# A change to a kernel

A Trainium2 kernel in Tile for eight cores. Each change is traced through the code before it is run; then its result is given, and at the end why.

## The inputs

From the reference program:

~~~python
kernel_name = 'mk_sandwich_d1_jaxref_r4_0585ee'
~~~

The reference program's inputs, by name, type and shape, before any split over the cores:

~~~text
L0_attn_x: bfloat16 [4, 1024, 256]
L0_attn_Wq: bfloat16 [256, 256]
L0_attn_bq: bfloat16 [256]
L0_attn_Wk: bfloat16 [256, 256]
L0_attn_bk: bfloat16 [256]
L0_attn_Wv: bfloat16 [256, 256]
L0_attn_bv: bfloat16 [256]
L0_attn_W1: bfloat16 [256, 256]
L0_attn_b1: bfloat16 [256]
L0_attn_W2: bfloat16 [1024, 256]
L0_attn_b2: bfloat16 [1024]
L0_attn_W3: bfloat16 [256, 1024]
L0_attn_b3: bfloat16 [256]
L0_ffn_Wq: bfloat16 [256, 256]
L0_ffn_Wk: bfloat16 [256, 256]
L0_ffn_Wv: bfloat16 [256, 256]
L0_ffn_Wo: bfloat16 [256, 256]
L0_ffn_g1: bfloat16 [256]
L0_ffn_b1: bfloat16 [256]
L0_ffn_g2: bfloat16 [256]
L0_ffn_b2: bfloat16 [256]
L0_ffn_Wg: bfloat16 [256, 8]
L0_ffn_W1: bfloat16 [8, 256, 128]
L0_ffn_W2: bfloat16 [8, 128, 256]
~~~

## The kernel

This version passes the check below. Parts that the changes do not touch are left out, as marked.

~~~python
import math
from contextlib import ExitStack
import concourse.bass as bass
from concourse import mybir
from concourse.kernels.custom_comms.operand import DstId, remote_transfer
from concourse.libnrt import (
    TRN2_NUM_CORES_PER_NODE,
    PhysicalAddress,
    get_dma_mask_from_physical,
    logical_to_physical_core_id,
)
from concourse.masks import make_identity
A = mybir.ActivationFunctionType
ALU = mybir.AluOpType
AX = mybir.AxisListType
F32 = mybir.dt.float32
BF = mybir.dt.bfloat16
NODE = TRN2_NUM_CORES_PER_NODE
EPS = 1e-5
LN_SCALE = 65536.0
def input_shard_spec():
    return {"L0_attn_x": ("core_a", None, None)}
# ... lines 23 to 40 left out
def kernel(tc, ins, outs):
    nc = tc.nc
    P = 128
    EN = mybir.EngineType
# ... lines 45 to 48 left out
    const = st.enter_context(tc.tile_pool(name="const", bufs=1))
    wk = st.enter_context(tc.tile_pool(name="wk", bufs=2))
    wb = st.enter_context(tc.tile_pool(name="wb", bufs=1))
    ptp = st.enter_context(tc.tile_pool(name="ptp", bufs=4))
    pss = st.enter_context(tc.tile_pool(name="pss", bufs=2, space=bass.MemoryType.PSUM))
    pso = st.enter_context(tc.tile_pool(name="pso", bufs=1, space=bass.MemoryType.PSUM))
    psg = st.enter_context(tc.tile_pool(name="psg", bufs=3, space=bass.MemoryType.PSUM))
    D, S, G, Y = nc.vector, nc.scalar, nc.gpsimd, nc.sync
    cols = [0]
    class T:
        @staticmethod
        def matmul(o, lhsT, rhs, **kw):
            n = 1
            for v in o.shape[1:]:
                n *= v
            cols[0] += n * lhsT.shape[0] // P
            return nc.tensor.matmul(o, lhsT=lhsT, rhs=rhs, **kw)
        @staticmethod
        def transpose(o, i, idn):
            cols[0] += i.shape[0]
            return nc.tensor.transpose(o, i, idn)
    st.enter_context(tc.manual_schedule())
    S.preload_act_table_set("natural_log_exp_and_others")
    X = ins["L0_attn_x"]
    NT = 1024
    xb = [const.tile([P, 8, 256], BF, name=f"x{b}") for b in range(2)]
    xo = [const.tile([P, 2, 256], BF, name=f"xo{b}") for b in range(2)]
    def load_x(b, h):
        Y.dma_start(
            out=xb[b][:, 4 * h : 4 * h + 4, :].rearrange("p (q t) d -> p q t d", t=2),
            in_=X[b, 512 * h : 512 * h + 512].rearrange("(q p t) d -> p q t d", p=P, t=2),
        )
    def wload(name, src, shape, eng=Y):
        t = const.tile(shape, BF, name=name)
        eng.dma_start(out=t[:], in_=src)
        return t
    def rows(k):
        return ins[k][:, :].rearrange("(o p) i -> p o i", p=P)
    ident = const.tile([P, P], BF, name="ident")
    make_identity(nc, ident[:])
    for t in range(4):
        Y.dma_start(
            out=xb[0][:, 2 * t : 2 * t + 2, :], in_=X[0, 256 * t : 256 * t + 256].rearrange("(p t) d -> p t d", t=2)
        )
    VEC = [
# ... lines 94 to 96 left out
    vrow = const.tile([24, P], BF, name="vrow")
# ... lines 98 to 107 left out
    w31 = wload("w31", rows("L0_attn_W3"), [P, 2, 1024])
    b3row = wload("b3row", ins["L0_attn_b3"][None, :], [1, 256])
    pid = nc.partition_id()
    quarter = pid % 4
    for b in range(2):
        Y.dma_start(
            out=xo[b][:], in_=X[b, bass.ds(quarter * 256, 256), :].rearrange("(p t) d -> p t d", t=2)
        )
    load_x(1, 0)
# ... lines 117 to 122 left out
    w1e = const.tile([P, 2, 8, 128], BF, name="w1e")
# ... lines 124 to 127 left out
    w2e = wload("w2e", ins["L0_ffn_W2"][:, :, :].rearrange("e p d -> p e d"), [P, 8, 256])
    ones = const.tile([P, 256], BF, name="ones")
    D.memset(ones[:], 1.0)
    epsb = const.tile([P, 3], F32, name="epsb")
    D.memset(epsb[:, 0:1], EPS)
    D.memset(epsb[:, 1:2], EPS * EPS)
    D.memset(epsb[:, 2:3], 0.5 * math.log(LN_SCALE))
    sel = const.tile([8, 8, P], BF, name="sel")
    D.tensor_copy(sel[:], ident[0:8, 0:8].unsqueeze(2).to_broadcast([8, 8, P]))
    identf = const.tile([P, P], F32, name="identf")
    D.tensor_copy(identf[:], ident[:])
    pmask = const.tile([P, 4], F32, name="pmask")
    D.tensor_reduce(
        out=pmask[:], in_=ident[:].rearrange("p (j e d) -> p e j d", e=4, d=16), axis=AX.XY, op=ALU.add
    )
    xna = [const.tile([P, 8, 258], BF, name=f"xna{b}") for b in range(2)]
    kt2 = [const.tile([P, 2, NT], BF, name=f"kt2_{b}") for b in range(2)]
    q2 = [const.tile([P, 2, 4, 256], BF, name=f"q2_{b}") for b in range(2)]
    va = [const.tile([P, 8, 16, 32], BF, name=f"va{b}") for b in range(2)]
    zr = [const.tile([P, 3, 2, 256], BF, name=f"zr{b}") for b in range(2)]
    zo = [const.tile([P, 2, 256], BF, name=f"zo{b}") for b in range(2)]
    gath = const.tile([P, 8, 2, 2, 256], BF, name="gath")
    u1 = [const.tile([P, 2, 256], F32, name=f"u1_{b}") for b in range(2)]
    nb1 = [const.tile([P, 2], F32, name=f"nb1_{b}") for b in range(2)]
    mx1 = [const.tile([P, 2], F32, name=f"mx1_{b}") for b in range(2)]
    rx1 = [const.tile([P, 2], F32, name=f"rx1_{b}") for b in range(2)]
    x2 = [const.tile([P, 2, 256], F32, name=f"x2_{b}") for b in range(2)]
    fin = [const.tile([P, 2, 256], BF, name=f"fin{b}") for b in range(2)]
    onT = [const.tile([P, 2, 256], BF, name=f"onT{b}") for b in range(2)]
    rd2 = [const.tile([P, 2, 16], F32, name=f"rd2_{b}") for b in range(2)]
    for b in range(2):
        D.memset(xna[b][:, :, 256:258], 1.0)
    def g_ps(shape, dt=F32):
        return psg.tile(shape, dt, name="g")
    def transp(dst, src, idn=None):
        T.transpose(dst, src, ident[:] if idn is None else idn)
    def rstd_of(dst, var, scale, bias_col):
        S.activation(dst, var, A.Ln, scale=scale, bias=epsb[:, bias_col : bias_col + 1])
        S.activation(dst, dst, A.Exp, scale=-0.5)
    def stats(src, mv):
        s6 = wk.tile([P, 6], F32, name="s6")
        D.bn_stats(s6[:], src)
        D.bn_aggr(mv, s6[:])
    def neg_prod(dst, a, b):
        D.scalar_tensor_tensor(out=dst, in0=a, scalar=-1.0, in1=b, op0=ALU.mult, op1=ALU.mult)
    def d_apply(dst, src, mean, rstd):
        D.tensor_scalar(out=dst, in0=src, scalar1=mean, scalar2=rstd, op0=ALU.subtract, op1=ALU.mult)
    W = {}
    vec = const.tile([P, 24], F32, name="vec")
    vecb = const.tile([P, 24], BF, name="vecb")
    def vcol(k, i):
        return vec[:, voff[k] + i : voff[k] + i + 1]
    def vcolb(k, i):
        return vecb[:, voff[k] + i : voff[k] + i + 1]
    def prep_vec():
        vps = g_ps([P, 24], BF)
        transp(vps[:], vrow[:], ident[0:24, 0:24])
        D.tensor_copy(vec[:], vps[:])
        D.tensor_copy(vecb[:], vps[:])
    def warm(n):
        ps = pso.tile([P, 256], F32, name="o")
        for _ in range(n):
            T.matmul(ps[:], lhsT=ones[:, 0:128], rhs=ones[:], start=True, stop=True)
    def warm_g(n):
        ps = g_ps([P, 256])
        while n > 0:
            w = min(n, 256)
            T.matmul(ps[:, 0:w], lhsT=ones[:, 0:128], rhs=ones[:, 0:w], start=True, stop=True)
            n -= w
    def copy_on(eng, dst, src):
        (S.copy if eng is S else D.tensor_copy)(dst, src)
    def wT_gen(name, blocks, shape, engs):
        dst = const.tile(shape, BF, name=name)
        W[name] = dst
        flat = dst[:].rearrange("p a b -> p (a b)")
        for n, s in enumerate(range(0, len(blocks), 4)):
            blk = blocks[s : s + 4]
            ps = pso.tile([P, 4 * P], BF, name="o") if n % 2 else g_ps([P, 4 * P], BF)
            for k, bl in enumerate(blk):
                transp(ps[:, k * P : k * P + P], bl)
            copy_on(engs[n % len(engs)], flat[:, s * P : (s + 4) * P], ps[:])
            yield
    def blk22(w):
        return [w[:, o, 128 * i : 128 * i + 128] for i in range(2) for o in range(2)]
    def prep_wc():
        wcT = const.tile([P, 2, 256], BF, name="wcT")
# ... lines 214 to 229 left out
        b1p = const.tile([P, 2], F32, name="b1p")
        D.tensor_tensor(
            out=b1p[:], in0=bps[:], in1=vec[:, voff["L0_attn_b1"] : voff["L0_attn_b1"] + 2], op=ALU.add
        )
        W["b1p"] = b1p
    def prep_mlp():
        yield from wT_gen("w1T", blk22(w11), [P, 2, 256], [D])
        prep_wc()
        yield
        yield from wT_gen(
            "w2T", [w21[:, o, 128 * i : 128 * i + 128] for i in range(2) for o in range(8)], [P, 2, 1024], [S]
        )
        yield from wT_gen(
            "w3T", [w31[:, o, 128 * i : 128 * i + 128] for i in range(8) for o in range(2)], [P, 8, 256], [D]
        )
    def prep_scale():
        for nm, w in (("wk", wkf), ("wq", wqf), ("wv", wvf)):
            s = wkf if nm == "wk" else const.tile([P, 2, 256], BF, name=nm + "s")
            for i in range(2):
                G.tensor_scalar(
                    out=s[:, i], in0=w[:, i], scalar1=vcol("L0_ffn_g1", i), scalar2=None, op0=ALU.mult
                )
            W[nm] = s
        W["w1s"], W["wgs"] = w1e, wg
    def prep_scale2():
        for i in range(2):
            G.tensor_scalar(
                out=W["wgs"][:, i], in0=wg[:, i], scalar1=vcol("L0_ffn_g2", i), scalar2=None, op0=ALU.mult
            )
            G.tensor_scalar(
                out=W["w1s"][:, i].rearrange("p e h -> p (e h)"), in0=w1e[:, i].rearrange("p e h -> p (e h)"),
                scalar1=vcol("L0_ffn_g2", i), scalar2=None, op0=ALU.mult,
            )
    def prep_ffn():
# ... lines 264 to 277 left out
        fb = const.tile([P, 12], F32, name="fb")
        D.tensor_copy(fb[:], bps[:])
        W["fb"] = fb
        cvb = const.tile([P, 2], BF, name="cvb")
# ... lines 282 to 288 left out
        rowb = const.tile([1, 264], BF, name="rowb")
        D.tensor_copy(rowb[:], rps[:])
        W["rowb"] = rowb
        yield
    def flag_of(val, n, lo, hi):
        ok = wk.tile([P, n], BF, name="fok")
        ok2 = wk.tile([P, n], BF, name="fok2")
        D.tensor_scalar(out=ok[:], in0=val, scalar1=lo, scalar2=None, op0=ALU.is_ge)
        D.tensor_scalar(out=ok2[:], in0=val, scalar1=hi, scalar2=None, op0=ALU.is_le)
        D.tensor_tensor(out=ok[:], in0=ok[:], in1=ok2[:], op=ALU.mult)
        yield
        fps = g_ps([1, n])
        T.matmul(fps[:], lhsT=ones[:, 0:1], rhs=ok[:], start=True, stop=True)
        fs = wk.tile([1, 1], F32, name="fs")
        D.reduce_sum(fs[:], fps[:], axis=AX.X)
        fi = wk.tile([1, 1], mybir.dt.int32, name="fi")
        D.tensor_scalar(out=fi[:], in0=fs[:], scalar1=128.0 * n - 0.5, scalar2=None, op0=ALU.is_lt)
        yield fi
    def load_flag(fi):
        return nc.values_load(
            fi[0:1, 0:1], engines=(EN.PE, EN.Activation, EN.DVE), min_val=0, max_val=1,
            skip_runtime_bounds_check_because="a comparison result is 0 or 1",
        )
    L = [dict(), dict()]
    def l1_init(b):
        d = L[b]
        d["mv"] = wk.tile([P, 8, 2], F32, name="mvx")
        d["rs"] = wk.tile([P, 8], F32, name="rsx")
        d["nb"] = wk.tile([P, 8], F32, name="nbx")
        d["s8"] = wk.tile([P, 8, 6], F32, name="s8x")
    def l1_stats(b, t0, t1):
        d = L[b]
        for t in range(t0, t1):
            D.bn_stats(d["s8"][:, t], xb[b][:, t])
        for t in range(t0, t1):
            D.bn_aggr(d["mv"][:, t], d["s8"][:, t])
    def l1_rstd(b, h):
        d, sl = L[b], slice(4 * h, 4 * h + 4)
        rstd_of(d["rs"][:, sl], d["mv"][:, sl, 1], 1.0, 0)
    def l1_nb(b, h):
        d, sl = L[b], slice(4 * h, 4 * h + 4)
        neg_prod(d["nb"][:, sl], d["mv"][:, sl, 0], d["rs"][:, sl])
    def l1_apply(b, t, eng):
        d = L[b]
        if eng is S:
            S.activation(
                xna[b][:, t, 0:256], xb[b][:, t], A.Identity, scale=d["rs"][:, t : t + 1], bias=d["nb"][:, t : t + 1]
            )
        elif eng is G:
            G.tensor_scalar(
                out=xna[b][:, t, 0:256], in0=xb[b][:, t], scalar1=d["mv"][:, t, 0:1], scalar2=d["rs"][:, t : t + 1],
                op0=ALU.subtract, op1=ALU.mult,
            )
        else:
            d_apply(xna[b][:, t, 0:256], xb[b][:, t], d["mv"][:, t, 0:1], d["rs"][:, t : t + 1])
    def l1_xT(b, h, engs):
        d = L[b]
        if h == 0:
            d["xnT"] = wb.tile([P, 2, NT], BF, name="xnT")
        for i in range(2):
            ps = g_ps([P, 512], BF)
            for t in range(4):
                transp(ps[:, t * P : t * P + P], xna[b][:, 4 * h + t, 128 * i : 128 * i + 128])
            copy_on(engs[i], d["xnT"][:, i, 512 * h : 512 * h + 512], ps[:])
    def l1_kmm(b, n, engs, hot=True):
        d = L[b]
        if n == 0:
            d["kT"] = wk.tile([P, 2, NT], BF, name="kT")
            d["ksq"] = wb.tile([P, 2, NT], BF, name="ksq")
        sl = slice(512 * n, 512 * n + 512)
        if hot:
            kp = pss.tile([P, 2, 512], F32, name="s")
            kps = [kp[:, 0], kp[:, 1]]
        else:
            kps = [g_ps([P, 512])[:] for _ in range(2)]
        for o in range(2):
# ... lines 365 to 369 left out
        for o in range(2):
            if engs[o] is D:
                D.tensor_scalar(
                    out=d["kT"][:, o, sl], in0=kps[o], scalar1=vcol("L0_attn_bk", o), scalar2=None, op0=ALU.add
                )
            else:
                S.activation(d["kT"][:, o, sl], kps[o], A.Identity, bias=vcol("L0_attn_bk", o))
    def l1_ksq(b, o, eng, c0=0, c1=1024):
        d = L[b]
        dst, src = d["ksq"][:, o, c0:c1], d["kT"][:, o, c0:c1]
        if eng is D:
            D.tensor_tensor(out=dst, in0=src, in1=src, op=ALU.mult)
        else:
            S.activation(dst, src, A.Square)
    def l1_q(b, sq):
        d = L[b]
        qps = g_ps([P, 2, 256])
        for o in range(2):
            for i in range(2):
                T.matmul(
                    qps[:, o], lhsT=W["wqT"][:, i, 128 * o : 128 * o + 128],
                    rhs=d["xnT"][:, i, bass.ds(quarter * 256, 256)], start=i == 0, stop=i == 1,
                )
        d["qf"] = qf = wk.tile([P, 2, 256], BF, name="qf")
        d["qsq"] = qsq = wb.tile([P, 2, 256], BF, name="qsq")
        for o in range(2):
            D.tensor_scalar(
                out=qf[:, o], in0=qps[:, o], scalar1=vcol("L0_attn_bq", o), scalar2=None, op0=ALU.add
            )
        if sq is S:
# ... lines 400 to 402 left out
    def l1_qnorm(b):
# ... lines 404 to 407 left out
        nq = wb.tile([P, 256], F32, name="nq")
        D.tensor_scalar(out=nq[:], in0=nps[:], scalar1=1e-24, scalar2=None, op0=ALU.max)
        yield
        S.activation(nq[:], nq[:], A.Ln, scale=LN_SCALE)
        rq = wb.tile([P, 256], BF, name="rq")
        S.activation(rq[:], nq[:], A.Exp, scale=-0.5, bias=epsb[:, 2:3])
        yield
        d["qh"] = qh = wk.tile([P, 2, 256], BF, name="qh")
# ... lines 416 to 418 left out
    def l1_knorm(b):
# ... lines 420 to 427 left out
        d["rk"] = rk = wk.tile([P, 8], F32, name="rk")
        D.tensor_scalar(out=rk[:], in0=nkp[:], scalar1=1e-24, scalar2=None, op0=ALU.max)
# ... lines 430 to 433 left out
    def l1_s(b, hot):
        d = L[b]
        kT, qh, rk = d["kT"], d["qh"], d["rk"]
        pt = wb.tile([P, 8, 256], BF, name="pt1")
        d["den"] = den = wk.tile([P, 2], F32, name="den1")
        d["xaT"] = xaT = wb.tile([P, 2, 256], BF, name="xaT")
        n = 4 if hot else 2
        def s_mm(k0):
            sps = pss.tile([P, 4, 256], F32, name="s") if hot else g_ps([P, 2, 256])
            for t in range(n):
                kt = k0 + t
                for o in range(2):
                    T.matmul(
                        sps[:, t], lhsT=kT[:, o, 128 * kt : 128 * kt + 128], rhs=qh[:, o],
                        start=o == 0, stop=o == 1,
                    )
            return sps
        def exps(sps, k0):
            for t in range(n):
                S.activation(pt[:, k0 + t], sps[:, t], A.Exp, scale=rk[:, k0 + t : k0 + t + 1])
        def pv(acc, qt, kts):
            for kt in kts:
                T.matmul(
                    acc[:], lhsT=pt[:, kt, 128 * qt : 128 * qt + 128], rhs=xna[b][:, kt, 0:257],
                    start=kt == 0, stop=kt == 7,
                )
        xa = wk.tile([P, 2, 256], BF, name="xa")
        rd = wk.tile([P, 2], F32, name="rd")
        def norm(acc, qt, eng):
            D.tensor_copy(den[:, qt : qt + 1], acc[:, 256:257])
            D.reciprocal(rd[:, qt : qt + 1], den[:, qt : qt + 1])
            if eng is S:
                S.activation(xa[:, qt], acc[:, 0:256], A.Copy, scale=rd[:, qt : qt + 1])
            else:
                D.tensor_scalar(
                    out=xa[:, qt], in0=acc[:, 0:256], scalar1=rd[:, qt : qt + 1], scalar2=None, op0=ALU.mult
                )
# ... lines 471 to 498 left out
        for qt in range(2):
# ... lines 500 to 504 left out
    def l1_safe(b):
        d = L[b]
        kT, qh, rk, xaT = d["kT"], d["qh"], d["rk"], d["xaT"]
        for qt in range(2):
            sq = wb.tile([P, NT], F32, name="ksq")
            for kt in range(8):
# ... lines 511 to 516 left out
                ss = wk.tile([P, P], F32, name="ss")
# ... lines 518 to 521 left out
            nm = wk.tile([P, 2], F32, name="nm")
            D.reduce_max(nm[:, 0:1], sq[:], axis=AX.X)
            D.tensor_scalar(out=nm[:, 1:2], in0=nm[:, 0:1], scalar1=-1.0, scalar2=None, op0=ALU.mult)
            pq = wb.tile([P, NT], BF, name="pt1")
            S.activation(pq[:], sq[:], A.Exp, bias=nm[:, 1:2])
            acc = g_ps([P, 257])
            for kt in range(8):
                pp = g_ps([P, P], BF)
                transp(pp[:], pq[:, 128 * kt : 128 * kt + 128])
                pts = wk.tile([P, P], BF, name="pts")
                D.tensor_copy(pts[:], pp[:])
                T.matmul(acc[:], lhsT=pts[:], rhs=xna[b][:, kt, 0:257], start=kt == 0, stop=kt == 7)
            rd = wk.tile([P, 1], F32, name="rds")
            D.reciprocal(rd[:], acc[:, 256:257])
            xa = wk.tile([P, 256], BF, name="xas")
# ... lines 537 to 541 left out
    def l1_mlp(b, hot, guard):
# ... lines 543 to 547 left out
        h1 = wb.tile([P, 2, 256], BF, name="h1")
# ... lines 549 to 573 left out
        h2 = wb.tile([P, 8, 256], BF, name="h2")
# ... lines 575 to 593 left out
        z = wb.tile([P, 2, 256], BF, name="z")
        mv = wk.tile([P, 2, 2], F32, name="mvy")
        mv1 = wk.tile([P, 2, 2], F32, name="mv1")
        rs = wk.tile([P, 3, 2], F32, name="rsy")
        ys = [g_ps([P, 256]) for _ in range(2)]
        for qt in range(2):
# ... lines 600 to 613 left out
        s6 = [wk.tile([P, 6], F32, name="s6") for _ in range(2)]
        for qt in range(2):
# ... lines 616 to 620 left out
        for qt in range(2):
# ... lines 622 to 629 left out
        for qt in range(2):
# ... lines 631 to 639 left out
    def l1_x2(b, eng):
        for qt in range(2):
            eng.tensor_scalar(
                out=x2[b][:, qt], in0=u1[b][:, qt], scalar1=mx1[b][:, qt : qt + 1], scalar2=rx1[b][:, qt : qt + 1],
                op0=ALU.subtract, op1=ALU.mult,
            )
    def drain(g):
        for _ in g:
            pass
    def proj_own(b, hot):
        zs = zo[b]
        for t in range(2):
# ... lines 652 to 661 left out
            for e in (0, 2):
# ... lines 663 to 666 left out
                )
            copy_on(S if hot and t == 0 else D, kt2[b][:, t, 0:256], kps[:])
            if t == 0:
                yield
                proj_v(b, 0, zs[:])
            yield
    def proj_v(b, s, zs):
        vps_ = g_ps([P, 2, 256])
        for k in range(2):
            for i in range(2):
                T.matmul(
                    vps_[:, k], lhsT=zs[:, i, 128 * k : 128 * k + 128], rhs=W["wv"][:, i], start=i == 0, stop=i == 1
                )
        D.tensor_copy(
            va[b][:, 2 * s : 2 * s + 2, :, 0:16], vps_[:].rearrange("p k (h d) -> p k h d", d=16)
        )
    def proj_slot(b, s):
        zs = zr[b][:, s - 1]
        kps = g_ps([P, 2, 256])
        for t in range(2):
            for i in range(2):
                T.matmul(
                    kps[:, t], lhsT=W["wk"][:, i, 128 * t : 128 * t + 128], rhs=zs[:, i], start=i == 0, stop=i == 1
                )
        D.tensor_copy(kt2[b][:, :, 256 * s : 256 * s + 256], kps[:])
        yield
        proj_v(b, s, zs)
        yield
    class Unit:
        def __init__(self, b, q0, nq, g, kts, first, last, part=None):
            self.b, self.q0, self.nq, self.g, self.kts = b, q0, nq, g, kts
            self.nk = len(kts)
            self.first, self.last, self.part = first, last, part
    def head_of(g, c):
        return 8 * (g // 2) + 4 * (c // 2) + 2 * (g % 2) + c % 2
    o_cur = {}
    o_part = {}
    def u_s(u):
        t, j = u.g // 2, 2 * (u.g % 2)
        u.sps = pss.tile([P, 2, u.nk, 2, u.nq], F32, name="s")
        for k, kt in enumerate(u.kts):
            for i in range(2):
                r = 64 * i
                T.matmul(
                    u.sps[:, i, k], lhsT=kt2[u.b][r : r + 64, t, 128 * kt : 128 * kt + 128],
                    rhs=q2[u.b][r : r + 64, t, j : j + 2, u.q0 : u.q0 + u.nq], start=True, stop=True,
                )
    def u_exp(u):
        u.pt = ptp.tile([P, 2, u.nk, 2, u.nq], BF, name="pt")
        S.activation(u.pt[:], u.sps[:], A.Exp, scale=0.25)
    def u_pv(u):
        if u.first:
            o_cur[0] = pso.tile([P, u.nq], F32, name="o")
        ops = o_cur[0]
        for k, kt in enumerate(u.kts):
            for c in range(4):
                T.matmul(
                    ops[32 * c : 32 * c + 32, :], lhsT=va[u.b][:, kt, head_of(u.g, c)], rhs=u.pt[:, c // 2, k, c % 2],
                    start=u.first and k == 0, stop=u.last and k == u.nk - 1,
                )
    def finish_group(u):
        nt = u.nq // P
        t0 = u.q0 // P
        if u.part == 0:
            op = const.tile([P, u.nq], F32, name=f"opart{u.g}")
            o_part[u.g] = op
            D.tensor_copy(op[:], o_cur[0][:])
            yield
            return
        osb = wk.tile([P, u.nq], F32, name="osb")
        if u.part == 1:
            D.tensor_tensor(out=osb[:], in0=o_cur[0][:], in1=o_part[u.g][:], op=ALU.add)
        else:
            D.tensor_copy(osb[:], o_cur[0][:])
        yield
        tp = g_ps([P, nt, P])
        for j in range(nt):
            transp(tp[:, j], osb[:, 128 * j : 128 * j + 128], identf[:])
        v = tp[:].rearrange("p j (c k) -> p j c k", k=32)
        rd = rd2[u.b][:, t0 : t0 + nt, 4 * u.g : 4 * u.g + 4]
        D.reciprocal(rd, v[:, :, :, 16])
        for i in range(2):
            h = 16 * head_of(u.g, 2 * i)
            D.tensor_tensor(
                out=onT[u.b][:, t0 : t0 + nt, h : h + 32].rearrange("p j (c k) -> p j c k", k=16),
                in0=v[:, :, 2 * i : 2 * i + 2, 0:16],
                in1=rd[:, :, 2 * i : 2 * i + 2].unsqueeze(3).to_broadcast([P, nt, 2, 16]), op=ALU.mult,
            )
        yield
    def attn_safe(b, q0, nq):
        for qt in range(q0 // P, (q0 + nq) // P):
            for h in range(16):
                t, r, e = h // 8, 64 * (h % 8 // 4), h % 4
                sps = pss.tile([P, 2, 512], F32, name="s")
                for n in range(2):
                    T.matmul(
                        sps[:, n], lhsT=q2[b][r : r + 64, t, e, 128 * qt : 128 * qt + 128],
                        rhs=kt2[b][r : r + 64, t, 512 * n : 512 * n + 512], start=True, stop=True,
                    )
                nm = wk.tile([P, 2], F32, name="nm")
                D.tensor_reduce(out=nm[:, 0:1], in_=sps[:], axis=AX.XY, op=ALU.max)
                D.tensor_scalar(out=nm[:, 1:2], in0=nm[:, 0:1], scalar1=-0.25, scalar2=None, op0=ALU.mult)
                pq = ptp.tile([P, NT], BF, name="pt")
                dn = wk.tile([P, 2], F32, name="dn")
                S.activation(
                    pq[:], sps[:].rearrange("p a b -> p (a b)"), A.Exp, scale=0.25, bias=nm[:, 1:2],
                    accum_out=dn[:, 0:1],
                )
                D.reciprocal(dn[:, 1:2], dn[:, 0:1])
                tp = g_ps([P, 8, P], BF)
                for kt in range(8):
                    transp(tp[:, kt], pq[:, 128 * kt : 128 * kt + 128])
                pts = ptp.tile([P, 8, P], BF, name="pt")
                D.tensor_copy(pts[:], tp[:])
                ops = g_ps([P, 16])
                for kt in range(8):
                    T.matmul(ops[:], lhsT=pts[:, kt], rhs=va[b][:, kt, h, 0:16], start=kt == 0, stop=kt == 7)
                D.tensor_scalar(
                    out=onT[b][:, qt, 16 * h : 16 * h + 16], in0=ops[:], scalar1=dn[:, 1:2], scalar2=None,
                    op0=ALU.mult,
                )
    def tail(b, q0, nq, hot):
        nt, t0 = nq // P, q0 // P
        ops = g_ps([P, 2, nq], BF)
        for j in range(nt):
            for i in range(2):
                transp(ops[:, i, 128 * j : 128 * j + 128], onT[b][:, t0 + j, 128 * i : 128 * i + 128])
        onF = wk.tile([P, 2, nq], BF, name="onF")
        D.tensor_copy(onF[:], ops[:])
        yield
        r1 = wk.tile([P, nt, 256], F32, name="r1")
        mv = wk.tile([P, nt, 2], F32, name="mvt")
        rs = wk.tile([P, nt], F32, name="rst")
        for j in range(nt):
            wps = g_ps([P, 256])
            T.matmul(wps[:], lhsT=ones[0:1, 0:128], rhs=W["rowb"][:, 0:256], start=True, stop=False)
            for i in range(2):
                T.matmul(wps[:], lhsT=onF[:, i, 128 * j : 128 * j + 128], rhs=wof[:, i], start=False, stop=i == 1)
            D.tensor_tensor(out=r1[:, j], in0=wps[:], in1=x2[b][:, t0 + j], op=ALU.add)
            stats(r1[:, j], mv[:, j])
            if not hot:
                yield
        rstd_of(rs[:], mv[:, :, 1], 1.0, 0)
        yield
        z2 = wk.tile([P, nt, 256], BF, name="z2")
# ... lines 812 to 815 left out
        for j in range(nt):
            for i in range(2):
                transp(zps[:, i, 128 * j : 128 * j + 128], z2[:, j, 128 * i : 128 * i + 128])
        z2T = wk.tile([P, 2, nq], BF, name="z2T")
        D.tensor_copy(z2T[:], zps[:])
        yield
        gps = g_ps([P, nt, 8])
        for j in range(nt):
            T.matmul(gps[:, j], lhsT=ones[0:1, 0:128], rhs=W["rowb"][:, 256:264], start=True, stop=False)
            for i in range(2):
                T.matmul(
                    gps[:, j], lhsT=z2T[:, i, 128 * j : 128 * j + 128], rhs=W["wgs"][:, i], start=False, stop=i == 1
                )
        gt = wk.tile([P, nt, 8], F32, name="gt")
        D.tensor_copy(gt[:], gps[:])
        m8 = wk.tile([P, nt, 8], F32, name="m8")
        for j in range(nt):
            D.max(m8[:, j], gt[:, j])
        ge = wk.tile([P, nt, 8], F32, name="ge")
        D.tensor_tensor(out=ge[:], in0=gt[:], in1=m8[:, :, 0:1].to_broadcast([P, nt, 8]), op=ALU.subtract)
        yield
        S.activation(ge[:], ge[:], A.Exp)
        mk = wk.tile([P, nt, 8], F32, name="mk")
        D.tensor_tensor(out=mk[:], in0=gt[:], in1=m8[:, :, 1:2].to_broadcast([P, nt, 8]), op=ALU.is_ge)
        hrs = []
        def h_mm(e2):
# ... lines 842 to 845 left out
            hr = wb.tile([P, 2, nq], BF, name=f"hr{e2}")
            for k in range(2):
                e = 2 * e2 + k
                if hot:
                    S.activation(hr[:, k], hp[:, k], A.Relu, bias=W["fb"][:, 4 + e : 5 + e])
                else:
                    D.tensor_scalar(
                        out=hr[:, k], in0=hp[:, k], scalar1=W["fb"][:, 4 + e : 5 + e], scalar2=0.0,
                        op0=ALU.add, op1=ALU.max,
                    )
            hrs.append(hr)
        h_mm(0)
        yield
        gsum = wk.tile([P, nt], F32, name="gsum")
        D.tensor_tensor(out=ge[:], in0=ge[:], in1=mk[:], op=ALU.mult)
        D.reduce_sum(gsum[:], ge[:], axis=AX.X)
        D.reciprocal(gsum[:], gsum[:])
        cw = wk.tile([P, nt, 8], BF, name="cw")
        D.tensor_tensor(out=cw[:], in0=ge[:], in1=gsum[:].unsqueeze(2).to_broadcast([P, nt, 8]), op=ALU.mult)
        h_mm(1)
        yield
        cps = g_ps([8, nq], BF)
        for j in range(nt):
            transp(cps[:, 128 * j : 128 * j + 128], cw[:, j])
        cwT = wk.tile([8, nq], BF, name="cwT")
        D.tensor_copy(cwT[:], cps[:])
# ... lines 872 to 875 left out
        hw = wb.tile([P, 8, nq], BF, name="h2")
        for e2 in range(4):
            bc = g_ps([P, 2, nq])
            for k in range(2):
                T.matmul(bc[:, k], lhsT=sel[:, 2 * e2 + k], rhs=cwT[:], start=True, stop=True)
            D.tensor_tensor(out=hw[:, 2 * e2 : 2 * e2 + 2], in0=bc[:], in1=hrs[e2][:], op=ALU.mult)
            yield
        mv2 = wk.tile([P, nt, 2], F32, name="mv2")
        rs2 = wk.tile([P, nt], F32, name="rs2")
        r2 = wk.tile([P, nt, 256], F32, name="r2")
        for j in range(nt):
            mps = g_ps([P, 256])
            for e in range(8):
                T.matmul(mps[:], lhsT=hw[:, e, 128 * j : 128 * j + 128], rhs=w2e[:, e], start=e == 0, stop=e == 7)
                if e == 3 and not hot:
                    yield
            D.tensor_tensor(out=r2[:, j], in0=mps[:], in1=r1[:, j], op=ALU.add)
            stats(r2[:, j], mv2[:, j])
            yield
        rstd_of(rs2[:], mv2[:, :, 1], 1.0, 0)
        yield
        nb = wk.tile([P, nt], F32, name="nbt")
        neg_prod(nb[:], mv2[:, :, 0], rs2[:])
        D.tensor_tensor(out=nb[:], in0=nb[:], in1=nb1[b][:, t0 : t0 + nt], op=ALU.add)
        t2 = r2
        for j in range(nt):
            D.scalar_tensor_tensor(
                out=t2[:, j], in0=r2[:, j], scalar=rs2[:, j : j + 1], in1=u1[b][:, t0 + j], op0=ALU.mult, op1=ALU.add
            )
            D.tensor_scalar(
                out=fin[b][:, t0 + j], in0=t2[:, j], scalar1=nb[:, j : j + 1], scalar2=None, op0=ALU.add
            )
        yield
    def flag2(chunks):
        res = []
        for key, (b, q0, nq) in chunks:
            nt, t0 = nq // P, q0 // P
            for f in flag_of(rd2[b][:, t0 : t0 + nt].rearrange("p a b -> p (a b)"), 16 * nt, 1e-17, 1e17):
                if f is not None:
                    FL[key] = f
                yield
    FL = {}
    def guard2(flag, chunks):
        f = load_flag(flag)
        with tc.If(f == 1, preferred_fallthrough_block=False):
            for b, q0, nq in chunks:
                attn_safe(b, q0, nq)
                drain(tail(b, q0, nq, True))
    def step(gens, n=1):
        r = None
        for _ in range(n):
            while gens:
                try:
                    r = next(gens[0])
                    break
                except StopIteration:
                    gens.pop(0)
        return r
    with tc.collective(
        replica_groups=[list(range(8))], shared_outs=[zr[0][:], zr[1][:], gath[:]], sems=5
    ) as cc:
        def exchange(b):
            for arm in tc.SwitchCoreId([EN.Pool], n=n_arms):
                rank, peers, root, rm = plans[arm.node_id_4 & 1][arm.pa.phys]
                tr = []
                for s, pd, m in peers:
                    pa = PhysicalAddress.from_phys(pd)
                    tr.append(
                        remote_transfer(
                            dst_ids=[DstId(rid=pa.rid, pnc=pa.pnc)], dma_engine_mask=m,
# ... lines 946 to 949 left out
            cc.wait_inc(cc.sems[b], 15, acquire=[zr[b][:]])
        def gather(k, parts):
            for arm in tc.SwitchCoreId([EN.Pool, EN.SP], n=n_arms):
                table = plans[arm.node_id_4 & 1]
                rank, peers, root, rm = table[arm.pa.phys]
                pa = PhysicalAddress.from_phys(root)
                for b, t0, t1 in parts:
                    cc.remote_dma_fused(
                        [
                            remote_transfer(
                                dst_ids=[DstId(rid=pa.rid, pnc=pa.pnc)], dma_engine_mask=rm,
                                remote_sem=cc.sems[k].sem, src=fin[b][:, t0:t1], dst=gath[:, rank, b, t0:t1],
                            )
                        ]
                    )
                if rank == 0:
                    base = arm.pa.phys // 8 * 8
                    tot = sum(bin(table[c][3]).count("1") for c in range(base, base + 8)) * len(parts)
                    cc.wait_inc(cc.sems[k], tot, acquire=[gath[:, :, b, t0:t1] for b, t0, t1 in parts])
                    for b, t0, t1 in parts:
                        for aa in range(2):
                            Y.dma_start(
                                out=out[2 * aa + b].rearrange("(r p t) d -> p r t d", r=4, t=2)[:, :, t0:t1],
                                in_=gath[:, 4 * aa : 4 * aa + 4, b, t0:t1],
                            )
        l1_init(0)
# ... lines 976 to 996 left out
        for b in range(2):
            G.memset(va[b][:, :, :, 16:32], 1.0)
        l1_q(0, D)
        l1_kmm(0, 1, (S, S))
# ... lines 1001 to 1008 left out
        step(pm, 5)
        sa = [l1_s(0, True)]
        drain(l1_knorm(0))
        step(sa)
# ... lines 1013 to 1029 left out
        l1_nb(1, 0)
        ma = [l1_mlp(0, True, True)]
        step(ma, 1)
        for t in range(4):
            l1_apply(1, t, S if t % 2 else G)
        step(ma, 2)
        l1_stats(1, 4, 6)
# ... lines 1037 to 1043 left out
            l1_apply(1, t, G)
        l1_kmm(1, 0, (S, S))
        step(ma, 1)
        warm(10)
        step(ma, 1)
        warm(4)
        l1_xT(1, 1, (S, S))
        l1_kmm(1, 1, (S, S))
        step(ma, 9)
        warm(4)
        exchange(0)
        l1_x2(0, G)
        prep_scale2()
        units = [Unit(0, 0, 256, g, (k,), k == 0, k == 1, 0) for g in range(4) for k in range(2)]
        units += [Unit(0, 0, 256, g, (k,), k == 2, k == 7, 1) for g in range(4) for k in range(2, 8)]
        units += [
            Unit(1, q0, 128, g, (2 * j, 2 * j + 1), j == 0, j == 3)
            for q0 in (0, 128) for g in range(4) for j in range(4)
        ]
        po = [proj_own(0, True)]
        step(po, 1)
        done = [-1]
        done = [-1]
        def b_chain():
            l1_q(1, D)
            yield
            qn, kn = l1_qnorm(1), l1_knorm(1)
            next(qn)
            l1_ksq(1, 0, D)
            yield "L"
            next(qn)
# ... lines 1075 to 1080 left out
            yield
            yield from l1_s(1, False)
            yield from l1_mlp(1, False, True)
            exchange(1)
            l1_x2(1, G)
            yield from proj_own(1, False)
            done[0] = 0
            for s in range(1, 4):
                yield
                yield from proj_slot(1, s)
                done[0] = s
        urgent = []
        fill = [b_chain()]
        u_s(units[0])
        u_s(units[1])
        u_exp(units[0])
        while po:
            step(po)
        warm_g(1024)
        aproj = [proj_slot(0, s) for s in range(1, 4)]
        for n, u in enumerate(units):
            if n + 1 < len(units):
                u_exp(units[n + 1])
            if n + 2 < len(units):
                nu = units[n + 2]
                while nu.b == 1 and done[0] < nu.kts[-1] // 2:
                    step(fill)
                u_s(nu)
            u_pv(u)
            step(urgent)
            if u.last:
                urgent.append(finish_group(u))
                step(urgent)
            if n == 32:
                fill.append(tail(0, 0, 256, False))
            if n == 49:
                def rest():
                    yield from tail(1, 0, 128, False)
                    yield from flag2([("a", (0, 0, 256)), ("b", (1, 0, 128))])
                fill.append(rest())
            cols[0] = 0
            if aproj and n >= 2:
                step(aproj, 2 if n % 2 else 1)
            elif step(fill) == "L":
                step(fill)
            if n < 60 and cols[0] < 448:
                warm_g(448 - cols[0])
        while urgent:
            step(urgent)
        while fill:
            step(fill)
        guard2(FL["a"], [(0, 0, 256)])
        guard2(FL["b"], [(1, 0, 128)])
        gather(2, [(0, 0, 2), (1, 0, 1)])
        fin_t = [tail(1, 128, 128, True)]
        fl3 = [flag2([("c", (1, 128, 128))])]
        step(fin_t, 4)
        step(fl3, 4)
        while fin_t:
            step(fin_t)
        guard2(FL["c"], [(1, 128, 128)])
        gather(3, [(1, 1, 2)])
    st.close()
~~~

## The check

Each version is built for the chip and then run in the instruction-level simulator with its race detector on. The run must end, and the outputs must be finite and agree with the reference within bounds. A version can fail by a data race, a semaphore race, a deadlock, NaN or inf, wrong values, a read of memory that it has not written, or a refusal by the build. The simulator fills memory that was never written with NaN and refuses most reads of bytes that still belong to an earlier tile. Tile gives a tile its slot at its first write; tiles of one tag take their slots in the order in which the code first writes them, while other ready work may be reordered; a deadlock over slots is found when the kernel is built.

## Change 1, to the kernel above

~~~diff
--- before.py
+++ after.py
@@ -140,6 +140,8 @@
     D.tensor_reduce(
         out=pmask[:], in_=ident[:].rearrange("p (j e d) -> p e j d", e=4, d=16), axis=AX.XY, op=ALU.add
     )
+    hmask = const.tile([P, 2], F32, name="hmask")
+    D.tensor_reduce(out=hmask[:], in_=ident[:].rearrange("p (r f) -> p r f", r=2), axis=AX.X, op=ALU.add)
     xna = [const.tile([P, 8, 258], BF, name=f"xna{b}") for b in range(2)]
     kt2 = [const.tile([P, 2, NT], BF, name=f"kt2_{b}") for b in range(2)]
     q2 = [const.tile([P, 2, 4, 256], BF, name=f"q2_{b}") for b in range(2)]
@@ -304,9 +306,9 @@
         fi = wk.tile([1, 1], mybir.dt.int32, name="fi")
         D.tensor_scalar(out=fi[:], in0=fs[:], scalar1=128.0 * n - 0.5, scalar2=None, op0=ALU.is_lt)
         yield fi
-    def load_flag(fi):
+    def load_flag(fi, extra=()):
         return nc.values_load(
-            fi[0:1, 0:1], engines=(EN.PE, EN.Activation, EN.DVE), min_val=0, max_val=1,
+            fi[0:1, 0:1], engines=(EN.PE, EN.Activation, EN.DVE) + extra, min_val=0, max_val=1,
             skip_runtime_bounds_check_because="a comparison result is 0 or 1",
         )
     L = [dict(), dict()]
@@ -754,37 +756,52 @@
             )
         yield
     def attn_safe(b, q0, nq):
-        for qt in range(q0 // P, (q0 + nq) // P):
-            for h in range(16):
-                t, r, e = h // 8, 64 * (h % 8 // 4), h % 4
-                sps = pss.tile([P, 2, 512], F32, name="s")
-                for n in range(2):
-                    T.matmul(
-                        sps[:, n], lhsT=q2[b][r : r + 64, t, e, 128 * qt : 128 * qt + 128],
-                        rhs=kt2[b][r : r + 64, t, 512 * n : 512 * n + 512], start=True, stop=True,
-                    )
-                nm = wk.tile([P, 2], F32, name="nm")
-                D.tensor_reduce(out=nm[:, 0:1], in_=sps[:], axis=AX.XY, op=ALU.max)
-                D.tensor_scalar(out=nm[:, 1:2], in0=nm[:, 0:1], scalar1=-0.25, scalar2=None, op0=ALU.mult)
-                pq = ptp.tile([P, NT], BF, name="pt")
-                dn = wk.tile([P, 2], F32, name="dn")
-                S.activation(
-                    pq[:], sps[:].rearrange("p a b -> p (a b)"), A.Exp, scale=0.25, bias=nm[:, 1:2],
-                    accum_out=dn[:, 0:1],
-                )
-                D.reciprocal(dn[:, 1:2], dn[:, 0:1])
-                tp = g_ps([P, 8, P], BF)
-                for kt in range(8):
-                    transp(tp[:, kt], pq[:, 128 * kt : 128 * kt + 128])
-                pts = ptp.tile([P, 8, P], BF, name="pt")
-                D.tensor_copy(pts[:], tp[:])
-                ops = g_ps([P, 16])
-                for kt in range(8):
-                    T.matmul(ops[:], lhsT=pts[:, kt], rhs=va[b][:, kt, h, 0:16], start=kt == 0, stop=kt == 7)
-                D.tensor_scalar(
-                    out=onT[b][:, qt, 16 * h : 16 * h + 16], in0=ops[:], scalar1=dn[:, 1:2], scalar2=None,
-                    op0=ALU.mult,
-                )
+        buf = wb.tile([P, 8, 256], BF, name="pt1")
+        pq = buf[:, 0:4].rearrange("p a b -> p (a b)")
+        pts = buf[:, 4:8].rearrange("p a (c d) -> p (a c) d", d=P)
+        with tc.For_i(0, 4) as e:
+            for qt in range(q0 // P, (q0 + nq) // P):
+                for t in range(2):
+                    for r in range(2):
+                        qm = wk.tile([P, 1, P], BF, name="qm")
+                        D.tensor_scalar(
+                            out=qm[:], in0=q2[b][:, t, bass.ds(e, 1), 128 * qt : 128 * qt + 128],
+                            scalar1=hmask[:, r : r + 1], scalar2=None, op0=ALU.mult,
+                        )
+                        sps = [g_ps([P, 512]) for _ in range(2)]
+                        nm = wk.tile([P, 4], F32, name="nm")
+                        for n in range(2):
+                            T.matmul(
+                                sps[n][:], lhsT=qm[:, 0], rhs=kt2[b][:, t, 512 * n : 512 * n + 512],
+                                start=True, stop=True,
+                            )
+                            D.reduce_max(nm[:, n : n + 1], sps[n][:], axis=AX.X)
+                        D.reduce_max(nm[:, 2:3], nm[:, 0:2], axis=AX.X)
+                        D.tensor_scalar(
+                            out=nm[:, 3:4], in0=nm[:, 2:3], scalar1=-0.25, scalar2=None, op0=ALU.mult
+                        )
+                        dn = wk.tile([P, 4], F32, name="dn")
+                        for n in range(2):
+                            S.activation(
+                                pq[:, 512 * n : 512 * n + 512], sps[n][:], A.Exp, scale=0.25, bias=nm[:, 3:4],
+                                accum_out=dn[:, n : n + 1],
+                            )
+                        D.reduce_sum(dn[:, 2:3], dn[:, 0:2], axis=AX.X)
+                        D.reciprocal(dn[:, 3:4], dn[:, 2:3])
+                        tp = g_ps([P, 8, P], BF)
+                        for kt in range(8):
+                            transp(tp[:, kt], pq[:, 128 * kt : 128 * kt + 128])
+                        D.tensor_copy(pts, tp[:])
+                        ops = g_ps([P, 1, 16])
+                        for kt in range(8):
+                            T.matmul(
+                                ops[:], lhsT=pts[:, kt], rhs=va[b][:, kt, bass.ds(e + (8 * t + 4 * r), 1), 0:16],
+                                start=kt == 0, stop=kt == 7,
+                            )
+                        D.tensor_scalar(
+                            out=onT[b][:, qt].rearrange("p (h d) -> p h d", d=16)[:, bass.ds(e + (8 * t + 4 * r), 1)],
+                            in0=ops[:], scalar1=dn[:, 3:4], scalar2=None, op0=ALU.mult,
+                        )
     def tail(b, q0, nq, hot):
         nt, t0 = nq // P, q0 // P
         ops = g_ps([P, 2, nq], BF)
@@ -906,21 +923,23 @@
                 out=fin[b][:, t0 + j], in0=t2[:, j], scalar1=nb[:, j : j + 1], scalar2=None, op0=ALU.add
             )
         yield
-    def flag2(chunks):
-        res = []
-        for key, (b, q0, nq) in chunks:
-            nt, t0 = nq // P, q0 // P
-            for f in flag_of(rd2[b][:, t0 : t0 + nt].rearrange("p a b -> p (a b)"), 16 * nt, 1e-17, 1e17):
-                if f is not None:
-                    FL[key] = f
-                yield
+    def flag2(key, b, q0, nq):
+        nt, t0 = nq // P, q0 // P
+        for f in flag_of(rd2[b][:, t0 : t0 + nt].rearrange("p a b -> p (a b)"), 16 * nt, 1e-17, 1e17):
+            FL[key] = f
+            yield
     FL = {}
-    def guard2(flag, chunks):
-        f = load_flag(flag)
+    def guard2(key, b, q0, nq, redo):
+        f = load_flag(FL[key], (EN.Pool, EN.SP))
         with tc.If(f == 1, preferred_fallthrough_block=False):
-            for b, q0, nq in chunks:
-                attn_safe(b, q0, nq)
+            attn_safe(b, q0, nq)
+            if redo:
                 drain(tail(b, q0, nq, True))
+    def guarded_tail(key, b, q0, nq):
+        yield from flag2(key, b, q0, nq)
+        guard2(key, b, q0, nq, False)
+        yield
+        yield from tail(b, q0, nq, False)
     def step(gens, n=1):
         r = None
         for _ in range(n):
@@ -1056,7 +1075,7 @@
         prep_scale2()
         units = [Unit(0, 0, 256, g, (k,), k == 0, k == 1, 0) for g in range(4) for k in range(2)]
         units += [Unit(0, 0, 256, g, (k,), k == 2, k == 7, 1) for g in range(4) for k in range(2, 8)]
-        units += [
+        units_b = [
             Unit(1, q0, 128, g, (2 * j, 2 * j + 1), j == 0, j == 3)
             for q0 in (0, 128) for g in range(4) for j in range(4)
         ]
@@ -1098,46 +1117,55 @@
             step(po)
         warm_g(1024)
         aproj = [proj_slot(0, s) for s in range(1, 4)]
-        for n, u in enumerate(units):
-            if n + 1 < len(units):
-                u_exp(units[n + 1])
-            if n + 2 < len(units):
-                nu = units[n + 2]
-                while nu.b == 1 and done[0] < nu.kts[-1] // 2:
+        def attend(us, hook):
+            for n, u in enumerate(us):
+                if n + 1 < len(us):
+                    u_exp(us[n + 1])
+                if n + 2 < len(us):
+                    nu = us[n + 2]
+                    while nu.b == 1 and done[0] < nu.kts[-1] // 2:
+                        step(fill)
+                    u_s(nu)
+                u_pv(u)
+                step(urgent)
+                if u.last:
+                    urgent.append(finish_group(u))
+                    step(urgent)
+                hook(n)
+                cols[0] = 0
+                if aproj and n >= 2:
+                    step(aproj, 2 if n % 2 else 1)
+                elif step(fill) == "L":
                     step(fill)
-                u_s(nu)
-            u_pv(u)
-            step(urgent)
-            if u.last:
-                urgent.append(finish_group(u))
+                if cols[0] < 448:
+                    warm_g(448 - cols[0])
+            while urgent:
                 step(urgent)
-            if n == 32:
-                fill.append(tail(0, 0, 256, False))
-            if n == 49:
-                def rest():
-                    yield from tail(1, 0, 128, False)
-                    yield from flag2([("a", (0, 0, 256)), ("b", (1, 0, 128))])
-                fill.append(rest())
-            cols[0] = 0
-            if aproj and n >= 2:
-                step(aproj, 2 if n % 2 else 1)
-            elif step(fill) == "L":
-                step(fill)
-            if n < 60 and cols[0] < 448:
-                warm_g(448 - cols[0])
-        while urgent:
-            step(urgent)
-        while fill:
+        attend(units, lambda n: None)
+        ta = [guarded_tail("a", 0, 0, 256)]
+        while done[0] < 1:
             step(fill)
-        guard2(FL["a"], [(0, 0, 256)])
-        guard2(FL["b"], [(1, 0, 128)])
-        gather(2, [(0, 0, 2), (1, 0, 1)])
+            step(ta)
+        fill += ta
+        def b0_rest():
+            yield from guarded_tail("b", 1, 0, 128)
+            gather(2, [(0, 0, 2), (1, 0, 1)])
+        def hook(n):
+            if n == 16:
+                fill.append(b0_rest())
+        u_s(units_b[0])
+        u_s(units_b[1])
+        u_exp(units_b[0])
+        attend(units_b, hook)
         fin_t = [tail(1, 128, 128, True)]
-        fl3 = [flag2([("c", (1, 128, 128))])]
+        fl3 = [flag2("c", 1, 128, 128)]
         step(fin_t, 4)
         step(fl3, 4)
         while fin_t:
             step(fin_t)
-        guard2(FL["c"], [(1, 128, 128)])
+            step(fill)
+        while fill:
+            step(fill)
+        guard2("c", 1, 128, 128, True)
         gather(3, [(1, 1, 2)])
     st.close()
~~~

### Trace

1. Hunks in order.
 - `hmask`, a `[P, 2]` F32 const tile, is reduced from `ident`.
 - `load_flag` takes extra engines.
 - `attn_safe` gets a `tc.For_i(0, 4)` body. It uses `wb` tag `pt1`, `wk` tags `qm`, `nm`, `dn`, and PSUM tag `g` instead of `pss` tag `s` and `ptp` tag `pt`.
 - `flag2`, `guard2` and the new `guarded_tail` handle one chunk each, and the flag also goes to Pool and SP.
 - The unit list splits into `units` (32) and `units_b` (32).
 - The loop becomes `attend`, with guard "a" in `ta` and guard "b" inside `fill`. `gather(2, ...)` moves into `b0_rest`, and the last tail interleaves with `fill`.

2. `hmask`. The view `"p (r f) -> p r f", r=2` is `[128, 2, 64]`. Reducing X gives 1.0 in column `p // 64`. `ident` is written by `make_identity` earlier, and all 128 rows of both columns are written before any read. The operand is a VectorE per-partition scalar in F32, which is legal.

3. Does the new score product give the old head? The old code contracted rows `r : r + 64` of `q2[..., t, e]`, with h = 8t + 4(r/64) + e.
 - The new one multiplies all 128 rows by `hmask[:, r : r + 1]`, so the other half adds zeros against `kt2[b][:, t]`.
 - First trip e=0, t=0, r=0 writes head 0. A middle trip e=2, t=1, r=0 writes head 10. The last, e=3, t=1, r=1, writes head 15.
 - `e + (8 * t + 4 * r)` gives the same numbers, so all 16 heads are covered once per `qt`. This closes on that index.

4. Shapes.
 - `q2[b][:, t, bass.ds(e, 1), ...]` is `[P, 1, 128]`, equal to `qm`.
 - `pq` is `buf[:, 0:4]` flattened, 1024 elements. `pts` is `buf[:, 4:8]` as `[P, 8, 128]`. The two halves do not overlap.
 - `ops` is `[P, 1, 16]`, the rhs is `[P, 1, 16]`, and the target in `onT` is `[P, 1, 16]`.
 - Each `sps[n]` is 512 fp32 = 2048 bytes, one bank. `tp` is 8·128·2 = 2048 bytes, one bank.

5. Softmax on the redo path. `nm[:, 0:2]` holds two maxima, column 2 their max, column 3 the negated scaled value. `dn[:, 0:2]` holds two accumulator outputs, column 2 their sum, column 3 its reciprocal. Every column is written before it is read.

6. PSUM slots inside the guard. `psg` has three: `sps[0]`, `sps[1]`, `tp`. `ops` takes the slot of `sps[0]`, whose last reader is the first `A.Exp`, issued before `tp` is filled. The next trip's tiles wait only on earlier copies. The guard's own rotation has no cycle. `pss` stays free for units in flight, and `pso` holding `o_cur` is untouched, so a guard in mid-group does not need their banks.

7. Loop engines. The `For_i` back edge is an all-engine barrier. Does an engine miss it? `engines=(EN.PE, EN.Activation, EN.DVE) + extra` with `(EN.Pool, EN.SP)` gives all five the same flag, so all five take the same branch.

8. Flags. `flag_of` yields None and then `fi`, and `FL[key] = f` keeps the second. `guard2` starts only after `yield from flag2(...)` ends, so None is never loaded. For "c", `step(fl3, 4)` exhausts the generator.

9. Is `rd2` complete when read? For "a", `attend(units, ...)` drains `urgent` first. For "b", the q0=0 units are n=0..15. The group ending at n=15 writes `osb` then, and its second step, writing `rd2` and `onT`, runs in `step(urgent)` at n=16, before `hook(16)`. The order holds.

10. Are the keys ready for `units_b`? `units_b[1]` needs kts 2, 3, so slot 1; `while done[0] < 1` supplies it. `units_b[2]` and `units_b[3]` are covered by the `nu` loop, which forces `done` to 2 and 3 at n=0 and n=1. `b_chain` is still first in `fill`, so those loops end.

11. Interleaving in `while done[0] < 1`. In the first attend, `aproj` takes n=2..6 (six yields plus one pop), so `fill` gets about 27 steps: n=0, 1 and 7..31. Could `b_chain` still hold `pt1` or two `g` tiles when step 3 of `ta` reaches the guard? `pt1` is held in `l1_s`, which precedes `l1_mlp`; `ys` and `h2` belong to `l1_mlp`. The yields of `l1_s`, `l1_mlp` and `b_chain` are partly left out. Twenty-seven steps make it likely that `l1_s` is past, but the exact position cannot be shown.

12. `wb` tag `h2` is shared by `l1_mlp` and `hw` of `tail`. `ta` reaches `hw` only after two flag yields, one guard yield and at least eight tail yields. `b_chain` advances once per `ta` step, so it should be in or past `proj_own` by then. No printed line places `hw` before the last read of the older `h2`.

13. The last tail against `b0_rest`. `hr0..hr3` and `h2` have one slot each. With `b_chain` forced early, `b0_rest` gets up to 16 steps after n=16: three for the guard and about thirteen in its tail, roughly through its `hw` writes. `fin_t` makes four steps first, which with `hot` end at the `z2T` copy, before `h_mm(0)`. After that each `fin_t` step is followed by a `fill` step, so `b0_rest` keeps advancing its reads. `fin_t` could wait for a slot, but a cycle needs `b0_rest` to be several steps further behind. `wk` tags have two slots for two tails.

14. `gather(2, ...)` follows guard "b" and the tail of b=1 inside `b0_rest`, and `ta` precedes `b0_rest` in `fill`. Thus `fin[0]` and `fin[1][:, 0:1]` are written before it. `while fill` empties it before guard "c" and `gather(3, ...)`, and the expected increments keep their formula.

15. Space: `qm` adds 2·256 bytes, `hmask` a few padded bytes, and `pt1` keeps its size. Growth is small.

16. Weighing. Values, ranges, flags and engine legality all close. The only open risk is a slot cycle from interleaved generators (steps 11 to 13), for which no printed line proves a cycle. The riskiest new access is `pt1` together with three `g` tiles inside guard "a". Its internal rotation closes on `A.Exp` freeing `sps[0]`, and its entry depends on `b_chain` being past `l1_s`. The forecast is a pass, with a build-time slot deadlock as the main alternative.

Verdict before the run: it passes the check (chance of passing: 62 in 100).

### Result

The version passed the check.

## Why change 1 passed

A near version read memory that it had not written, or went out of bounds:

~~~text
concourse.bass_interp.WorkerFailure: Worker process crashed during simulation: 1 (exit code 1), 2 (exit code 1), 3 (exit code 1), 4 (exit code 1), 5 (exit code 1), 6 (exit code 1), 7 (exit code 1), 8 (exit code 1)
Worker 1 raised RuntimeError: Attempt to read data for sbuf tensor kt2_1_198 (id: 35) accessed memory that's uninitialized
(The other workers' errors are in this exception's `raised`, and on stderr.)
~~~

From that version to this one:

~~~diff
--- before.py
+++ after.py
@@ -1144,5 +1144,5 @@
         attend(units, lambda n: None)
         ta = [guarded_tail("a", 0, 0, 256)]
-        while done[0] < 0:
+        while done[0] < 1:
             step(fill)
             step(ta)
~~~

The most delicate place is the seam where the unit list was cut. In `attend`, only units from index 2 on are gated, by `while nu.b == 1 and done[0] < nu.kts[-1] // 2`. The first two, `u_s(units_b[0])` and `u_s(units_b[1])`, are now issued before `attend(units_b, hook)` and bypass that gate.

`units_b[1]` has kts (2, 3), so it reads columns 256 to 511 of `kt2[1]`. Those are written by `proj_slot(1, 1)`, after which `b_chain` sets `done[0] = 1`. `units_b[0]` has kts (0, 1) and needs only `done[0] = 0`. Hence `while done[0] < 1` is exactly the missing gate: 3 // 2 = 1. Units 2 and 3 then make the inner loop demand 2 and 3.

The near version stops at `while done[0] < 0`, which guarantees only slot 0. Its message names `kt2_1` as uninitialized, so the reader is very likely `u_s(units_b[1])`; the message does not name the instruction. In the passing kernel before the change, these units were ordinary `nu` entries of one list, so the inner loop gated them all.

The rule comes from the code and the message: a tile region that a plain matmul reads must be written by code issued before that matmul.

On a chip. No chip run of this version is shown, and a pass in the simulator leaves that open.

The trace in hindsight. The forecast was right. Step 10 decided it: it computed that `units_b[1]` needs slot 1 and that `while done[0] < 1` supplies it, which is what the near run confirms. Step 16 nevertheless named `pt1` as the riskiest access. Step 6 is false in "The next trip's tiles wait only on earlier copies": `psg` has three slots, and of the four slot reuses in a trip two wait on `A.Exp`, one on `D.tensor_copy(pts, tp[:])` and one on the final `D.tensor_scalar`; no cycle follows. Steps 11 to 13 rested on left-out yields of `l1_s`, `l1_mlp`, `b_chain` and `tail`; the result settles that no slot deadlock arises there.

To carry over. When one software-pipelined list is split in two, check the prologue units issued ahead of the second loop: any readiness gate that sat inside the loop must be restated before them, with the bound of the most demanding prologue unit.
